# A change to a kernel

A Trainium2 kernel in raw Bass. Each change is traced through the code before it is run; then its result is given, and at the end why.

## The inputs

From the reference program:

~~~python
kernel_name = 'mk_metaformer_d2_conv_nchw512_r4_cc1b7e'
~~~

The reference program's inputs, by name, type and shape:

~~~text
x: float32 [2, 128, 64, 64]
L0_conv_w1: float32 [128, 1, 64, 1]
L0_conv_w2: float32 [128, 1, 1, 64]
L0_conv_g1: float32 [128]
L0_conv_b1: float32 [128]
L0_conv_g2: float32 [128]
L0_conv_b2: float32 [128]
L0_conv_lw1: float32 [256, 128]
L0_conv_lb1: float32 [256]
L0_conv_lw2: float32 [128, 256]
L0_conv_lb2: float32 [128]
L0_ffn_Wr: float32 [8, 128]
L0_ffn_br: float32 [8]
L0_ffn_W1: float32 [8, 128, 512]
L0_ffn_b1: float32 [8, 512]
L0_ffn_W2: float32 [8, 512, 128]
L0_ffn_b2: float32 [8, 128]
L1_conv_w1: float32 [8, 128]
L1_conv_b1: float32 [8]
L1_conv_w2: float32 [128, 8]
L1_conv_b2: float32 [128]
L1_ffn_gate_w: float32 [128, 8]
L1_ffn_gate_b: float32 [8]
L1_ffn_w1: float32 [8, 128, 512]
L1_ffn_b1: float32 [8, 512]
L1_ffn_w2: float32 [8, 512, 128]
L1_ffn_b2: float32 [8, 128]
~~~

## The kernel

This version passes the check below. Parts that the changes do not touch are left out, as marked.

~~~python
from contextlib import ExitStack, contextmanager
import numpy as np
import concourse.bass as bass
from concourse import mybir
ALU = mybir.AluOpType
ACT = mybir.ActivationFunctionType
AX = mybir.AxisListType
F32 = mybir.dt.float32
BF16 = mybir.dt.bfloat16
I32 = mybir.dt.int32
U32 = mybir.dt.uint32
P = 128
IMAGES, SIDE = 2, 64
TOKENS = SIDE * SIDE
BLOCKS = TOKENS // P
GROUP = 4
GROUPS = BLOCKS // GROUP
EXPERTS, CHOICES, HIDDEN = 8, 2, 512
CHUNKS = HIDDEN // P
PAIRS = CHOICES * TOKENS
SLOTS = 256
HALVES = SLOTS // P
TILES = (PAIRS - EXPERTS) // SLOTS + EXPERTS
EMPTY = 2 * PAIRS
RING = 4
KERNELS = 7
UNITS = 4
BIAS = CHUNKS + 1
PEEL = 7
AHEAD = 4
# ... lines 31 to 42 stand in the diff
    def __init__(self, sem=None, eng=None, start=0):
        self.sem, self.eng, self.n, self.x = sem, eng, start, None
    def value(self, back=0):
        n = self.n - back
        return n if self.x is None else self.x + n
    def step(self, ins=None):
        self.n += 1
        if ins is not None:
            ins.then_inc(self.sem, 1)
    def wait(self, back=0):
        self.eng.wait_ge(self.sem, self.value(back))
# ... lines 54 to 63 left out
class Tile:
    def __init__(self, unit, j, i=None):
        self.s, self.i = unit * TILES + j, i
        run = next(r for r in RUNS if unit in r)
        self.first, self.last = run[0] * TILES, (run[-1] + 1) * TILES - 1
        self.loop_unit, self.loop_at = unit, j
    def at(self, d=0):
# ... lines 71 to 118 left out
def build(nc, x, L0_conv_w1, L0_conv_w2, L0_conv_g1, L0_conv_b1, L0_conv_g2, L0_conv_b2, L0_conv_lw1, L0_conv_lb1,
# ... lines 120 to 122 left out
    with ExitStack() as ctx:
        def sb(name, shape, dt=F32):
            return ctx.enter_context(nc.sbuf_tensor(name, shape, dt))
        def ps(name, shape, dt=F32):
            return ctx.enter_context(nc.psum_tensor(name, shape, dt))
        def sem(name):
            return ctx.enter_context(nc.semaphore(name))
        xn_rows = [nc.dram_tensor(f"xn_rows{u}", [TOKENS, P], F32).ap() for u in range(UNITS)]
        y_rows = [nc.dram_tensor(f"y_rows{u}", [PAIRS, P], F32).ap() for u in range(UNITS)]
# ... lines 132 to 137 stand in the diff
        before = sb("before", [P, P], BF16)
        lane = sb("lane", [P, P, BLOCKS], BF16)
        block_no = sb("block_no", [P, TILES * HALVES, BLOCKS], BF16)
        tile_no = sb("tile_no", [P, TILES])
        expert_no = sb("expert_no", [P, EXPERTS])
# ... lines 143 to 147 left out
        conv_w = sb("conv_w", [P, 2, SIDE])
# ... lines 149 to 157 left out
        bias = [sb(f"bias{l}", [P, BIAS, EXPERTS]) for l in range(2)]
# ... lines 159 to 165 left out
        mix_b2 = sb("mix_b2", [P, 1])
        stats = sb("stats", [P, BLOCKS, 6])
# ... lines 168 to 173 stand in the diff
        dots = sb("dots", [P, IMAGES])
        gates = sb("gates", [P, 5, IMAGES])
# ... lines 176 to 189 left out
        n_tiles = sb("n_tiles", [P, 4, EXPERTS])
# ... lines 191 to 198 left out
        lines = shared[:, 12 * P:14 * P].rearrange("p (k b s) -> p k b s", k=2, b=IMAGES)
        hot_block = sb("hot_block", [P, 2, TILES * HALVES, BLOCKS], BF16)
        place_b = sb("place_b", [P, 2, BLOCKS], BF16)
        tile_cmp = sb("tile_cmp", [P, TILES, EXPERTS])
        tile_e = sb("tile_e", [P, TILES])
        rows_f = sb("rows_f", [P, 2, TILES * HALVES])
        bias_mul = sb("bias_mul", [P, TILES, EXPERTS])
# ... lines 206 to 211 stand in the diff
        mix_hot = sb("mix_hot", [P, 3, KERNELS])
        g_slot = sb("g_slot", [P, RING, HALVES], U32)
        s_slot = sb("s_slot", [P, RING, HALVES], U32)
        b_slot = sb("b_slot", [P, 2, BIAS])
# ... lines 216 to 226 left out
        turn_ps = ps("turn_ps", [P, 2, 512])
        acc_ps = ps("acc_ps", [P, 512])
        s_par = sem("params_loaded")
        s_x = [[sem(f"image{b}_part{q}_loaded") for q in range(2)] for b in range(IMAGES)]
        s_const = sem("constants_made")
# ... lines 232 to 234 left out
        s_freed = [sem(f"turn_bank{i}_freed") for i in range(2)]
        s_acc = sem("acc_bank_filled")
        s_acc_free = sem("acc_bank_freed")
        s_ready = sem("vector_result_for_tensor")
        s_ln = sem("normalised_group_for_tensor")
# ... lines 240 to 248 stand in the diff
        s_gath = [sem(f"gathered{i}") for i in range(RING)]
        s_w = [sem(f"weights_loaded{i}") for i in range(RING)]
# ... lines 251 to 256 left out
        s_yr_ps = sem("out_rows_turned")
        s_yr_sb = sem("out_rows_copied")
# ... lines 259 to 265 stand in the diff
        W2 = [L0_ffn_W2, L1_ffn_w2]
        small = [
            (conv_w[:, 0, :], L0_conv_w1.rearrange("c a h b -> c (a h b)")),
            (conv_w[:, 1, :], L0_conv_w2.rearrange("c a b w -> c (a b w)")),
# ... lines 270 to 287 left out
            (mix_w1[:, :], L1_conv_w1),
            (mix_w2[:, :], L1_conv_w2),
# ... lines 290 to 296 stand in the diff
            def load_weights(t, d):
                unit, at = t.at(d)
                layer, i = divmod(unit, IMAGES)
                if t.old(d - RING):
                    sp.wait_ge(s_y_ps, t.done(d - RING))
# ... lines 302 to 307 left out
            def store_normalised(u):
                sp.wait_ge(s_xn, u + 1)
                sp.dma_start(xn_rows[u].rearrange("(p t) c -> p t c", t=BLOCKS), work_tok[0]) \
                    .then_inc(s_xn_st[u], 16)
            def load_outputs(u):
                last = Tile(u, TILES - 1)
                for d in range(RING):
                    sp.wait_ge(s_scat[last.slot(RING, -d)], last.landed(-d, HALVES))
# ... lines 316 to 334 stand in the diff
            for b in range(IMAGES):
                for q in range(2):
                    h = TOKENS // 2
                    sp.dma_start(state[b][:, q * h:(q + 1) * h],
                                 x[b].rearrange("c h w -> c (h w)")[:, q * h:(q + 1) * h]).then_inc(s_x[b][q], 16)
                if b == 0:
                    for to, source in small:
                        sp.dma_start(to, source).then_inc(s_par, 16)
# ... lines 343 to 359 stand in the diff
                               pattern=[[P, IMAGES], [-1, IMAGES], [1, P]], channel_multiplier=-2).then_inc(s_const, 1)
            pool.memset(resets[:, :, 0:1], 0.0).then_inc(s_const, 1)
            pool.iota(lane[:], [[1, P], [0, BLOCKS]], base=0, channel_multiplier=0, **big).then_inc(s_const, 1)
            pool.iota(block_no[:], [[1, TILES * HALVES], [0, BLOCKS]], base=0, channel_multiplier=0, **big).then_inc(s_const, 1)
            pool.iota(tile_no[:], [[1, TILES]], base=0, channel_multiplier=0, **big).then_inc(s_const, 1)
            pool.iota(row_hi[:], [[TOKENS, CHOICES]], base=0, channel_multiplier=BLOCKS, **big).then_inc(s_const, 1)
            pool.iota(row_lo[:], [[1, BLOCKS]], base=1, channel_multiplier=0, **big).then_inc(s_const, 1)
# ... lines 367 to 372 stand in the diff
                pool.sem_inc(s_begun, 1)
                for h in range(HALVES):
                    pool.indirect_dma_start(xg[:, s, h, :], None, xn_rows[t.at(d)[0]],
                                            bass.IndirectOffsetOnAxis(ap=g_slot[:, s, h:h + 1], axis=0)) \
                        .then_inc(s_gath[s], 16)
            def scatter(t, d):
                s = t.slot(RING, d)
                pool.wait_ge(s_yr_sb, t.done(d))
                pool.sem_inc(s_begun, 1)
# ... lines 382 to 386 left out
            for u in range(UNITS):
                if begins_run(u):
                    pool.wait_ge(s_xn_st[u], 16)
                    for d in range(AHEAD - 1):
                        gather(Tile(u, 0), d)
                def step(t):
                    if t.has(AHEAD - 1):
                        if t.i is None and t.at(AHEAD - 1) == (u + 1, 0):
                            pool.wait_ge(s_xn_st[u + 1], 16)
                        gather(t, AHEAD - 1)
                    if t.has(-2):
                        scatter(t, -2)
                tile_steps(pool, u, step, plan(u))
# ... lines 400 to 417 stand in the diff
                               .rearrange("p a h -> p (a h)"), ACT.Copy).then_inc(s_g_idx, 1)
            def copy_x(t, d):
# ... lines 420 to 422 left out
                act.activation(xT[:, t.slot(2, d), :], xT_ps[:, 0:SLOTS], ACT.Copy).then_inc(s_xt_sb, 1)
            def activate(t):
                s = t.slot(2)
# ... lines 426 to 431 stand in the diff
                func = ACT.Gelu if unit // IMAGES else ACT.Gelu_apprx_tanh
                for c in range(CHUNKS):
                    if c % 2 == 0:
                        act.wait_ge(s_h_ps, t.done(0, 2, c // 2 + 1))
                    ins = act.activation(hT[:, s, c, :], h_ps[c // 2][:, c % 2, :], func, bias=b_slot[:, s, c:c + 1])
                    if c % 2:
                        ins.then_inc(s_h_sb, 1)
# ... lines 439 to 445 left out
            def copy_rows(t, d):
                s = t.slot(RING, d)
                unit, at = t.at(d)
                if t.old(d - RING):
                    act.wait_ge(s_scat[s], t.landed(d - RING, HALVES))
# ... lines 451 to 453 left out
                act.activation(yr[:, s, :, :], yr_ps[:, 0:HALVES, :], ACT.Copy).then_inc(s_yr_sb, 1)
            def route_slots(u):
                act.wait_ge(s_exp_in, 2 + u)
                act.activation(prob[:], za[:], ACT.Exp).then_inc(s_exp, 1)
# ... lines 458 to 465 stand in the diff
            def last_turn(b):
# ... lines 467 to 480 stand in the diff
                    if t.has(0):
                        activate(t)
                    if t.has(-1):
                        copy_y(t, -1)
# ... lines 485 to 501 stand in the diff
        def _(pe):
            used = [0]
            def use():
                n = used[0]
                used[0] += 1
                pe.wait_ge(s_freed[n % 2], n // 2 + 1)
                return turn_ps[:, n % 2, :]
            def turn_blocks(source, group, to_tokens=True):
                bank = use()
                for k in range(GROUP):
                    t = group * GROUP + k
                    mm = pe.transpose(bank[:, k * P:(k + 1) * P], source(t), ident[:])
                mm.then_inc(s_turned, 1)
            def channel(b):
                return lambda t: state[b][:, t * P:(t + 1) * P]
# ... lines 517 to 522 left out
            def route_turn(u):
                layer, b = divmod(u, IMAGES)
                pe.wait_ge(s_state, u + 1)
                pe.wait_ge(s_acc_free, 2 * u + 1)
# ... lines 527 to 530 left out
            def route_slots(u):
# ... lines 532 to 536 left out
            def route_invert(u):
                pe.wait_ge(s_acc_free, 2 * u + 2)
                n = TILES * HALVES
                for k in range(CHOICES):
                    pe.wait_ge(s_hot, u * CHOICES + k + 1)
# ... lines 542 to 545 left out
                    mm.then_inc(s_hot_used, 1)
# ... lines 547 to 550 left out
            def turn_x(t, d):
                pe.wait_ge(s_gath[t.slot(RING, d)], t.landed(d, HALVES))
# ... lines 553 to 585 left out
            def mix_turn(b):
                turn_back(lambda t: work_tok[0][:, t, :])
                turn_back(lambda t: tok[b][:, t, :])
            def mix_score(b):
                wait_ready()
                bank = use()
                pe.matmul(bank[0:EXPERTS, 0:1], mix_w1T[:], gap[:], start=True, stop=True).then_inc(s_turned, 1)
# ... lines 593 to 595 left out
            def last_turn(b):
                turn_back(lambda t: tok[b][:, t, :])
            def tiles(u):
                if begins_run(u):
                    turn_x(Tile(u, 0), 0)
                def step(t):
                    if t.has(1):
                        turn_x(t, 1)
                    if t.has(0):
                        up(t)
                    if t.has(-1):
                        down(t, -1)
                    if t.has(-2):
                        turn_y(t, -2)
# ... lines 610 to 616 stand in the diff
                pe.transpose(bank[:, j * P:(j + 1) * P], lw1[:, j, :], ident[:])
                mm = pe.transpose(bank[:, (2 + j) * P:(3 + j) * P], lw2[:, j, :], ident[:])
# ... lines 619 to 628 left out
            for layer in range(2):
# ... lines 630 to 647 stand in the diff
                for b in range(IMAGES):
# ... lines 649 to 663 left out
            pe.transpose(bank[0:IMAGES, 0:P], gates[:, 1, :], ident[:]).then_inc(s_turned, 1)
            wait_ready()
            bank = use()
            pe.transpose(bank[:, 0:IMAGES], soft[:, 2, :], ident[0:IMAGES, 0:IMAGES]).then_inc(s_turned, 1)
            route_turn(0)
            route_slots(0)
            route_invert(0)
            for u in range(UNITS):
                tiles(u)
        @block.vector
        def _(dve):
            own = Count(s_own, dve)
            turned = Count(s_turned, dve)
            def op(ins):
                own.step(ins)
                own.wait()
            def read(n=None):
                bank = turned.n % 2
                turned.step()
                turned.wait()
                return turn_ps[:, bank, :]
# ... lines 685 to 691 left out
            def moments(st, n, m, v, tmp, eps):
# ... lines 693 to 695 left out
                op(dve.scalar_tensor_tensor(tmp, tmp, 0.25, tmp, ALU.mult, ALU.mult))
                op(dve.tensor_tensor(v, st[:, :, 2], st[:, :, 5], ALU.add))
                op(dve.scalar_tensor_tensor(v, v, 1.0 / (2 * n), tmp, ALU.mult, ALU.add))
                op(dve.tensor_scalar(v, v, eps, None, ALU.add))
# ... lines 700 to 741 stand in the diff
            dve.tensor_copy(lw2T.rearrange("p a j -> p (a j)"), bank[:, 2 * P:4 * P]).then_inc(s_freed[(turned.n - 1) % 2], 1)
            bank = read()
# ... lines 744 to 746 left out
            for layer in range(2):
                at = 3 * P + layer * EXPERTS
                op(dve.tensor_copy(bias[layer][:, CHUNKS, :], bank[:, at:at + EXPERTS]))
            for layer in range(2):
                ins = dve.tensor_copy(bias[layer][:, 0:CHUNKS, :], bias1[layer][:].rearrange("p e c -> p c e"))
            ins.then_inc(s_freed[(turned.n - 1) % 2], 1)
            op(dve.tensor_reduce(router_sum[:], router[:], AX.X, ALU.add))
            op(dve.tensor_scalar(router_sum[:], router_sum[:], -1.0 / P, None, ALU.mult))
            dve.tensor_scalar(router[:, 0, :], router[:, 0, :], router_sum[:, 0:1], None, ALU.add)
# ... lines 756 to 772 stand in the diff
            rsqrt(var[:, 0:2], rstd[:, 0:2], tmp_s[:, 0:2])
            op(dve.tensor_tensor(line_mul[:], gamma[:], rstd[:, 0:2], ALU.mult))
            op(dve.tensor_tensor(line_add[:], mean[:, 0:2], line_mul[:], ALU.mult))
# ... lines 776 to 781 left out
            dve.tensor_reduce(dots[:], lines[:, 0, :, :], AX.X, ALU.add).then_inc(s_ready, 1)
            bank = read()
            op(dve.tensor_copy(gates[:, 0, :], bank[:, 0:IMAGES]))
            dve.sem_inc(s_freed[(turned.n - 1) % 2], 1)
            dve.sem_inc(s_ready, 1)
# ... lines 787 to 789 left out
            dve.sem_inc(s_ready, 1)
            dve.sem_inc(s_freed[(turned.n - 1) % 2], 1)
            bank = read()
            op(dve.tensor_scalar(gates[:, 1, :], bank[:, 0:IMAGES], lb2[:], None, ALU.add))
            dve.sem_inc(s_ready, 1)
            dve.sem_inc(s_freed[(turned.n - 1) % 2], 1)
# ... lines 796 to 798 left out
            dve.tensor_scalar(soft_s[:, 1:2], soft_s[:, 0:1], -1.0, None, ALU.mult).then_inc(s_exp_in, 1)
# ... lines 800 to 802 left out
            dve.sem_inc(s_ready, 1)
            dve.sem_inc(s_freed[(turned.n - 1) % 2], 1)
            bank = read()
            op(dve.tensor_copy(gates[:, 2, :], bank[:, 0:IMAGES]))
            dve.sem_inc(s_freed[(turned.n - 1) % 2], 1)
            def gate(b):
                dve.scalar_tensor_tensor(state[b][:], work[b][:], gates[:, 2, b:b + 1], state[b][:],
                                         ALU.mult, ALU.add).then_inc(s_state, 1)
# ... lines 811 to 814 left out
            def route(u):
                layer, b = divmod(u, IMAGES)
                hot = u % 2
                full = [P, BLOCKS, EXPERTS]
# ... lines 819 to 824 stand in the diff
                dve.sem_inc(s_acc_free, 1)
                op(dve.tensor_tensor(z[:], z[:], bc(router_b[:, layer, :].unsqueeze(1), full), ALU.add))
                op(dve.tensor_reduce(top[:, 0, :], z[:], AX.X, ALU.max))
                op(dve.tensor_tensor(za[:], z[:], bc(top[:, 0, :].unsqueeze(2), full), ALU.subtract))
                dve.sem_inc(s_exp_in, 1)
# ... lines 830 to 840 left out
                dve.sem_inc(s_freed[(turned.n - 1) % 2], 1)
                bank = read()
                op(dve.tensor_copy(total[:].rearrange("p e t -> p (e t)"), bank[:, 0:EXPERTS * BLOCKS]))
                dve.sem_inc(s_freed[(turned.n - 1) % 2], 1)
# ... lines 845 to 851 left out
                op(dve.tensor_tensor_scan(n_tiles[:, 2, :], n_tiles[:, 1, :], n_tiles[:, 0, :], 0.0, ALU.mult, ALU.add))
                op(dve.tensor_tensor(n_tiles[:, 3, :], n_tiles[:, 2, :], n_tiles[:, 0, :], ALU.subtract))
                op(dve.tensor_scalar(n_tiles[:, 3, :], n_tiles[:, 3, :], float(SLOTS), None, ALU.mult))
# ... lines 855 to 860 stand in the diff
                    op(dve.tensor_copy(place_i[:, 0, :], place[:, 0, :]))
                    op(dve.tensor_scalar(place_i[:, 1, :], place_i[:, 0, :], P - 1, None, ALU.bitwise_and))
# ... lines 863 to 868 stand in the diff
                    dve.tensor_tensor(hot_lane, lane[:], bc(place_b[:, 0, :].unsqueeze(1), [P, P, BLOCKS]),
                                      ALU.is_equal)
                    op(dve.tensor_tensor(hot_block[:, 0, :, :], block_no[:],
                                         bc(place_b[:, 1, :].unsqueeze(1), [P, n, BLOCKS]), ALU.is_equal))
                    op(dve.tensor_tensor(hot_block[:, 1, :, :], hot_block[:, 0, :, :],
# ... lines 874 to 883 stand in the diff
                op(dve.tensor_tensor(prob[:], prob[:], bc(top[:, 2, :].unsqueeze(2), full), ALU.mult))
                for k in range(CHOICES):
                    op(dve.tensor_tensor(za[:], prob[:], chosen[:, k, :, :].rearrange("p e t -> p t e"), ALU.mult))
                    op(dve.tensor_reduce(share[b][:, k, :], za[:], AX.X, ALU.add))
                if layer == 0:
                    op(dve.tensor_tensor(top[:, 3, :], share[b][:, 0, :], share[b][:, 1, :], ALU.add))
# ... lines 890 to 923 stand in the diff
                                                       share[b][:, k, t:t + 1], tok[b][:, t, :], ALU.mult, ALU.add)
                        if last and t % GROUP == GROUP - 1:
                            ins.then_inc(s_ln, 1)
                    if not last:
                        op(ins)
            def mix(b):
                for t in range(BLOCKS):
                    ins = dve.bn_stats(stats[:, t, :], tok[b][:, t, :])
# ... lines 932 to 945 stand in the diff
                dve.sem_inc(s_ready, 1)
                bank = read()
                op(dve.tensor_scalar(mix_s[:, 0:1], bank[:, 0:1], mix_b2[:], 0.0, ALU.add, ALU.max))
                dve.sem_inc(s_freed[(turned.n - 1) % 2], 1)
# ... lines 950 to 953 left out
                op(dve.tensor_scalar(mix_hot[:, 0, :], step_no[:], mix_s[:, 1:2], mix_s[:, 3:4], ALU.is_equal, ALU.mult))
                op(dve.tensor_scalar(mix_hot[:, 1, :], step_no[:], -1.0, mix_s[:, 1:2], ALU.add, ALU.is_equal))
# ... lines 956 to 978 stand in the diff
                route(b)
            dve.sem_inc(s_buf, 1)
            for b in range(IMAGES):
                combine(b)
                mix(b)
                dve.sem_inc(s_buf, 1)
# ... lines 985 to 992 stand in the diff
        'L0_conv_lb1', 'L0_conv_lw2', 'L0_conv_lb2', 'L0_ffn_Wr', 'L0_ffn_br', 'L0_ffn_W1', 'L0_ffn_b1', 'L0_ffn_W2',
# ... lines 994 to 1008 left out
~~~

## The check

Each version is built for the chip and then run in the instruction-level simulator with its race detector on. The run must end, and the outputs must be finite and agree with the reference within bounds. A version can fail by a data race, a semaphore race, a deadlock, NaN or inf, wrong values, a read of memory that it has not written, or a refusal by the build. The simulator fills memory that was never written with NaN and refuses most reads of bytes that still belong to an earlier tile.

## Change 1, to the kernel above

~~~diff
--- before.py
+++ after.py
@@ -31,12 +31,12 @@
 TURNS = (TILES - AHEAD - PEEL) // RING
 RUNS = [(0, 1), (2,), (3,)]
 WHEN = [
-    [(7, "route_turn", 1), (11, "route_slots", 1), (15, "route_store", 1), (15, "route_invert", 1)],
-    [(3, "outputs", 0), (15, "mix_turn", 0), (19, "mix_score", 0), (39, "outputs", 1), (39, "route_turn", 2),
-     (39, "route_slots", 2), (39, "route_store", 2), (39, "route_invert", 2)],
-    [(7, "mix_turn", 1), (11, "mix_score", 1), (31, "route_turn", 3), (39, "route_slots", 3),
-     (39, "route_store", 3), (39, "route_invert", 3)],
-    [(0, "outputs", 2), (11, "last_turn", 0), (15, "last_store", 0), (39, "outputs", 3), (39, "last_turn", 1),
+    [(7, "route_turn", 1), (7, "route_slots", 1), (11, "route_rows", 1), (11, "route_store", 1), (11, "route_invert", 1)],
+    [(3, "outputs", 0), (7, "mix_turn", 0), (11, "mix_score", 0), (39, "outputs", 1), (39, "route_turn", 2),
+     (39, "route_slots", 2), (39, "route_rows", 2), (39, "route_store", 2), (39, "route_invert", 2)],
+    [(3, "mix_turn", 1), (7, "mix_score", 1), (31, "route_turn", 3), (31, "route_slots", 3),
+     (35, "route_rows", 3), (35, "route_store", 3), (35, "route_invert", 3)],
+    [(0, "outputs", 2), (7, "last_turn", 0), (7, "last_store", 0), (39, "outputs", 3), (39, "last_turn", 1),
      (39, "last_store", 1)],
 ]
 class Count:
@@ -132,6 +132,7 @@
         state = [sb(f"state{b}", [P, TOKENS]) for b in range(IMAGES)]
         tok = [sb(f"tok{b}", [P, BLOCKS, P]) for b in range(IMAGES)]
         work = [sb(f"work{i}", [P, TOKENS]) for i in range(3)]
+        tok_flat = [t[:].rearrange("p t c -> p (t c)") for t in tok]
         work_tok = [w[:].rearrange("p (t c) -> p t c", t=BLOCKS) for w in work]
         ident = sb("ident", [P, P])
         ones = sb("ones", [P, P], BF16)
@@ -168,6 +169,7 @@
         mean = sb("mean", [P, BLOCKS])
         rstd = sb("rstd", [P, BLOCKS])
         var = sb("var", [P, BLOCKS])
+        shift = sb("shift", [P, BLOCKS])
         tmp_s = sb("tmp_s", [P, BLOCKS])
         line_mul = sb("line_mul", [P, 2])
         line_add = sb("line_add", [P, 2])
@@ -206,6 +208,7 @@
         tile_expert = [sb(f"tile_expert{i}", [P, TILES], I32) for i in range(2)]
         tile_rows = [sb(f"tile_rows{i}", [P, TILES, 2, HALVES]) for i in range(2)]
         tile_bias = [sb(f"tile_bias{i}", [P, TILES, BIAS]) for i in range(2)]
+        gap_parts = sb("gap_parts", [P, GROUPS])
         gap = sb("gap", [P, 1])
         mix_h = sb("mix_h", [EXPERTS, 1])
         mix_s = sb("mix_s", [P, 4])
@@ -240,9 +243,14 @@
         s_state = sem("state_for_tensor")
         s_exp_in = sem("exp_input_ready")
         s_exp = sem("exp_done")
+        s_stats = sem("token_statistics_ready")
+        s_mul = sem("products_with_conv_weights_made")
+        s_mul_used = sem("work2_product_summed")
         s_xn = sem("normalised_rows_ready")
         s_xn_st = [sem(f"normalised_rows_stored{u}") for u in range(UNITS)]
-        s_table = sem("tile_tables_ready")
+        s_experts = sem("tile_experts_ready")
+        s_rows = sem("tile_rows_ready")
+        s_biases = sem("tile_biases_ready")
         s_hot = sem("one_hots_ready")
         s_hot_used = sem("one_hots_used")
         s_g_idx = sem("gather_rows_set")
@@ -259,7 +267,7 @@
         s_scat = [sem(f"scattered{i}") for i in range(RING)]
         s_begun = sem("indirect_dmas_begun")
         s_buf = sem("work_buffers_free")
-        s_y_in = [sem(f"expert_rows_loaded{u}") for u in range(UNITS)]
+        s_y_in = [[sem(f"outputs{u}_choice{k}_loaded") for k in range(CHOICES)] for u in range(UNITS)]
         s_out = sem("image_out_ready")
         s_done = sem("output_stored")
         W1 = [L0_ffn_W1, L1_ffn_w1]
@@ -290,7 +298,10 @@
             (mix_b1[:, :], L1_conv_b1.rearrange("(c a) -> c a", a=1)),
             (mix_b2[:, :], L1_conv_b2.rearrange("(c a) -> c a", a=1)),
         ]
-        CONSTS = 14
+        IDENT, CONSTS = 2, 16
+        def banks_read(eng, n):
+            for i in range(2):
+                eng.wait_ge(s_freed[i], (n + 1 - i) // 2 + 1)
         block = ctx.enter_context(nc.Block())
         @block.sync
         def _(sp):
@@ -316,19 +327,21 @@
                 sp.wait_ge(s_buf, u + 1)
                 for k in range(CHOICES):
                     sp.dma_start(work_tok[1 + k], y_rows[u].rearrange("(k p t) c -> k p t c", k=CHOICES, t=BLOCKS)[k]) \
-                        .then_inc(s_y_in[u], 16)
+                        .then_inc(s_y_in[u][k], 16)
             def store_image(b):
-                sp.wait_ge(s_out, b + 1)
-                sp.dma_start(out[b].rearrange("c h w -> c (h w)"), state[b][:]).then_inc(s_done, 16)
+                for q in range(2):
+                    half = slice(q * TOKENS // 2, (q + 1) * TOKENS // 2)
+                    sp.wait_ge(s_out, 2 * b + q + 1)
+                    sp.dma_start(out[b].rearrange("c h w -> c (h w)")[:, half], state[b][:, half]).then_inc(s_done, 16)
             def weights(u):
                 if begins_run(u):
-                    sp.wait_ge(s_table, u + 1)
+                    sp.wait_ge(s_experts, u + 1)
                     for d in range(AHEAD - 1):
                         load_weights(Tile(u, 0), d)
                 def step(t):
                     if t.has(AHEAD - 1):
                         if t.i is None and t.at(AHEAD - 1) == (u + 1, 0):
-                            sp.wait_ge(s_table, u + 2)
+                            sp.wait_ge(s_experts, u + 2)
                         load_weights(t, AHEAD - 1)
                 tile_steps(sp, u, step, plan(u, route_store=store_normalised, outputs=load_outputs,
                                              last_store=store_image))
@@ -343,17 +356,18 @@
             store_normalised(0)
             for u in range(UNITS):
                 weights(u)
-            sp.wait_ge(s_done, 16 * IMAGES)
+            sp.wait_ge(s_done, 16 * 2 * IMAGES)
         @block.gpsimd
         def _(pool):
             big = dict(allow_small_or_imprecise_dtypes=True)
             pool.memset(ident[:], 0.0).then_inc(s_const, 1)
+            pool.wait_ge(s_const, 1)
+            pool.affine_select(out=ident[:], in_=ident[:], compare_op=ALU.not_equal, fill=1.0, base=0,
+                               pattern=[[-1, P]], channel_multiplier=1).then_inc(s_const, 1)
             pool.memset(ones[:], 1.0).then_inc(s_const, 1)
             pool.memset(spread, 0.0).then_inc(s_const, 1)
             pool.memset(resets[:], 1.0).then_inc(s_const, 1)
-            pool.wait_ge(s_const, 4)
-            pool.affine_select(out=ident[:], in_=ident[:], compare_op=ALU.not_equal, fill=1.0, base=0,
-                               pattern=[[-1, P]], channel_multiplier=1).then_inc(s_const, 1)
+            pool.wait_ge(s_const, IDENT + 3)
             pool.affine_select(out=before[:], in_=ones[:], compare_op=ALU.is_ge, fill=0.0, base=-1,
                                pattern=[[1, P]], channel_multiplier=-1).then_inc(s_const, 1)
             pool.affine_select(out=spread, in_=spread, compare_op=ALU.not_equal, fill=1.0, base=0,
@@ -367,6 +381,18 @@
             pool.iota(rank_no[:], [[-1, EXPERTS]], base=EXPERTS, channel_multiplier=0, **big).then_inc(s_const, 1)
             pool.iota(expert_no[:], [[1, EXPERTS]], base=0, channel_multiplier=0, **big).then_inc(s_const, 1)
             pool.iota(step_no[:], [[1, KERNELS]], base=0, channel_multiplier=0, **big).then_inc(s_const, 1)
+            for b in range(IMAGES):
+                banks_read(pool, 2 * IMAGES * GROUPS - (GROUPS if b == 0 else 0) + (3 if b else 0))
+                if b == 0:
+                    pool.wait_ge(s_par, 16 * len(small))
+                img = work[b][:].rearrange("p (h w) -> p h w", h=SIDE)
+                by_h, by_w = (m.rearrange("p (h w) -> p h w", h=SIDE) for m in (tok_flat[b], work[2][:]))
+                pool.tensor_tensor(by_h, img, conv_w[:, 0, :].unsqueeze(2).to_broadcast([P, SIDE, SIDE]), ALU.mult) \
+                    .then_inc(s_mul, 1)
+                if b:
+                    pool.wait_ge(s_mul_used, b)
+                pool.tensor_tensor(by_w, img, conv_w[:, 1, :].unsqueeze(1).to_broadcast([P, SIDE, SIDE]), ALU.mult) \
+                    .then_inc(s_mul, 1)
             def gather(t, d):
                 s = t.slot(RING, d)
                 pool.wait_ge(s_g_idx, t.done(d))
@@ -400,18 +426,21 @@
         @block.scalar
         def _(act):
             turned = Count(s_turned, act)
-            def copy_turned(to, source=lambda bank: bank):
-                for g in range(1, GROUPS, 2):
-                    turned.step()
-                    s = turned.n % 2
-                    turned.step()
-                    turned.wait()
-                    act.activation(to(g), source(turn_ps[:, s, :]), ACT.Copy).then_inc(s_freed[s], 1)
+            def next_bank():
+                s = turned.n % 2
+                turned.step()
+                turned.wait()
+                return s, turn_ps[:, s, :]
             def to_tokens(b):
-                copy_turned(lambda g: tok[b][:, g * GROUP:(g + 1) * GROUP, :],
-                            lambda bank: bank.rearrange("p (t c) -> p t c", t=GROUP))
-            def to_channels(dst):
-                copy_turned(lambda g: dst[:, g * 512:(g + 1) * 512])
+                for g in range(GROUPS):
+                    s, bank = next_bank()
+                    act.activation(tok[b][:, g * GROUP:(g + 1) * GROUP, :], bank.rearrange("p (t c) -> p t c", t=GROUP),
+                                   ACT.Copy).then_inc(s_freed[s], 1)
+            def to_channels(dst, sums=None):
+                for g in range(GROUPS):
+                    s, bank = next_bank()
+                    more = {} if sums is None else dict(accum_out=sums[:, g:g + 1])
+                    act.activation(dst[:, g * 512:(g + 1) * 512], bank, ACT.Copy, **more).then_inc(s_freed[s], 1)
             def set_gather(t, d):
                 unit, at = t.at(d)
                 act.activation(g_slot[:, t.slot(RING, d), :], tile_rows[unit % 2][:, bass.ds(at, 1), 0, :]
@@ -426,6 +455,8 @@
                 unit, at = t.at()
                 if t.old(-2):
                     act.wait_ge(s_y_sb, t.done(-2))
+                if t.i is None and at == 0:
+                    act.wait_ge(s_biases, unit + 1)
                 act.activation(b_slot[:, s, :], tile_bias[unit % 2][:, bass.ds(at, 1), :]
                                .rearrange("p a n -> p (a n)"), ACT.Copy).then_inc(s_bias, 1)
                 act.wait_ge(s_bias, t.done())
@@ -458,8 +489,16 @@
                 turned.n += 2
             def route_turn(u):
                 to_tokens(u % IMAGES)
+            def route_rows(u):
+                if u:
+                    act.wait_ge(s_xn_st[u - 1], 16)
+                act.wait_ge(s_stats, u + 1)
+                for t in range(BLOCKS):
+                    ins = act.activation(work_tok[0][:, t, :], tok[u % IMAGES][:, t, :], ACT.Identity,
+                                         bias=shift[:, t:t + 1], scale=rstd[:, t:t + 1])
+                ins.then_inc(s_xn, 1)
             def mix_turn(b):
-                to_channels(work[1])
+                to_channels(work[1], gap_parts)
                 to_channels(state[b])
             def mix_score(b):
                 turned.n += 2
@@ -467,14 +506,14 @@
                 to_channels(state[b])
             def tiles(u):
                 if begins_run(u):
-                    act.wait_ge(s_table, u + 1)
+                    act.wait_ge(s_rows, u + 1)
                     for d in range(AHEAD):
                         set_gather(Tile(u, 0), d)
                     copy_x(Tile(u, 0), 0)
                 def step(t):
                     if t.has(AHEAD):
                         if t.i is None and t.at(AHEAD) == (u + 1, 0):
-                            act.wait_ge(s_table, u + 2)
+                            act.wait_ge(s_rows, u + 2)
                         set_gather(t, AHEAD)
                     if t.has(1):
                         copy_x(t, 1)
@@ -485,17 +524,19 @@
                     if t.has(-2):
                         copy_rows(t, -2)
                 tile_steps(act, u, step, plan(u, route_turn=route_turn, route_slots=route_slots, mix_turn=mix_turn,
-                                              mix_score=mix_score, last_turn=last_turn))
-            turned.n += 3
+                                              route_rows=route_rows, mix_score=mix_score, last_turn=last_turn))
             for b in range(IMAGES):
                 to_tokens(b)
-                to_channels(work[b])
+            to_channels(work[0])
+            turned.n += 3
+            to_channels(work[1])
             act.wait_ge(s_exp_in, 1)
             act.activation(soft[:, 1, :], soft[:, 0, :], ACT.Exp, bias=soft_s[:, 1:2], accum_out=soft_s[:, 2:3]) \
                 .then_inc(s_exp, 1)
             turned.n += 5
             route_turn(0)
             route_slots(0)
+            route_rows(0)
             for u in range(UNITS):
                 tiles(u)
         @block.tensor
@@ -610,7 +651,19 @@
                 tile_steps(pe, u, step, plan(u, route_turn=route_turn, route_slots=route_slots,
                                              route_invert=route_invert, mix_turn=mix_turn, mix_score=mix_score,
                                              last_turn=last_turn))
-            pe.wait_ge(s_const, CONSTS + 2)
+            ln = [0]
+            def turn_back(source, groups=range(GROUPS)):
+                for g in groups:
+                    ln[0] += 1
+                    pe.wait_ge(s_ln, ln[0])
+                    turn_blocks(source, g)
+            pe.wait_ge(s_const, IDENT)
+            for b in range(IMAGES):
+                for g in range(GROUPS):
+                    if g % (GROUPS // 2) == 0:
+                        pe.wait_ge(s_x[b][g // (GROUPS // 2)], 16)
+                    turn_blocks(channel(b), g)
+            turn_back(lambda t: tok[0][:, t, :])
             pe.wait_ge(s_par, 16 * len(small))
             bank = use()
             for j in range(2):
@@ -630,18 +683,8 @@
                 mm = pe.transpose(bank[:, layer * EXPERTS:(layer + 1) * EXPERTS], router[:, layer, :],
                                   ident[0:EXPERTS, 0:EXPERTS])
             mm.then_inc(s_turned, 1)
-            ln = [0]
-            def turn_back(source, groups=range(GROUPS)):
-                for g in groups:
-                    ln[0] += 1
-                    pe.wait_ge(s_ln, ln[0])
-                    turn_blocks(source, g)
-            for b in range(IMAGES):
-                for g in range(GROUPS):
-                    if g % (GROUPS // 2) == 0:
-                        pe.wait_ge(s_x[b][g // (GROUPS // 2)], 16)
-                    turn_blocks(channel(b), g)
-                turn_back(lambda t: tok[b][:, t, :])
+            turn_back(lambda t: tok[1][:, t, :])
+            pe.wait_ge(s_const, CONSTS)
             wait_ready()
             bank = use()
             for row in range(IMAGES):
@@ -700,42 +743,33 @@
             def token_stats(eps):
                 moments(stats[:], P // 2, mean[:], var[:], tmp_s[:], eps)
                 rsqrt(var[:], rstd[:], tmp_s[:])
-            def copied(n=None):
-                for i in range(2):
-                    dve.wait_ge(s_freed[i], (turned.n + 1 - i) // 2 + 1)
             def to_tokens(b):
                 for g in range(GROUPS):
                     s = turned.n % 2
-                    if g % 2 == 0:
-                        dve.tensor_copy(tok[b][:, g * GROUP:(g + 1) * GROUP, :],
-                                        read().rearrange("p (t c) -> p t c", t=GROUP)).then_inc(s_freed[s], 1)
-                    else:
-                        turned.step()
+                    turned.step()
                     dve.wait_ge(s_freed[s], (turned.n - 1) // 2 + 2)
                     for t in range(g * GROUP, (g + 1) * GROUP):
                         ins = dve.bn_stats(stats[:, t, :], tok[b][:, t, :])
                 op(ins)
-            def to_channels(dst):
-                for g in range(0, GROUPS, 2):
-                    s = turned.n % 2
-                    dve.tensor_copy(dst[:, g * 512:(g + 1) * 512], read()).then_inc(s_freed[s], 1)
-                    turned.step()
-                copied()
-            def normalise(src, dst, signal):
+            def to_channels(groups=GROUPS):
+                turned.n += groups
+                banks_read(dve, turned.n)
+            def normalise(src, dst):
                 for g in range(GROUPS):
                     for t in range(g * GROUP, (g + 1) * GROUP):
                         ins = dve.tensor_scalar(dst[:, t, :], src[:, t, :], mean[:, t:t + 1], rstd[:, t:t + 1],
                                                 ALU.subtract, ALU.mult)
-                    if signal:
-                        ins.then_inc(s_ln, 1)
-                if not signal:
-                    op(ins)
+                    ins.then_inc(s_ln, 1)
             def bc(ap, shape):
                 return ap.to_broadcast(shape)
             for i in range(2):
                 dve.sem_inc(s_freed[i], 1)
             dve.sem_inc(s_acc_free, 1)
-            dve.wait_ge(s_const, CONSTS + 2)
+            to_tokens(0)
+            turned.n += GROUPS
+            token_stats(1e-6)
+            normalise(tok[0], tok[0])
+            turned.n += GROUPS
             dve.wait_ge(s_par, 16 * len(small))
             bank = read()
             dve.tensor_copy(lw1T.rearrange("p a j -> p (a j)"), bank[:, 0:2 * P])
@@ -756,17 +790,18 @@
             dve.tensor_scalar(router[:, 1, :], router[:, 1, :], router_sum[:, 1:2], None, ALU.add).then_inc(s_ready, 1)
             bank = read()
             dve.tensor_copy(routerT[:].rearrange("p l e -> p (l e)"), bank[:, 0:2 * EXPERTS]).then_inc(s_freed[(turned.n - 1) % 2], 1)
+            turned.n -= 2 * GROUPS + 3
+            to_tokens(1)
+            token_stats(1e-6)
+            normalise(tok[1], tok[1])
+            turned.n += 2 * GROUPS + 3
             for b in range(IMAGES):
-                to_tokens(b)
-                token_stats(1e-6)
-                normalise(tok[b], tok[b], True)
-                to_channels(work[b])
-                img = work[b][:].rearrange("p (h w) -> p h w", h=SIDE)
-                mul = work[2][:].rearrange("p (h w) -> p h w", h=SIDE)
-                op(dve.tensor_tensor(mul, img, bc(conv_w[:, 0, :].unsqueeze(2), [P, SIDE, SIDE]), ALU.mult))
-                op(dve.tensor_reduce(lines[:, 0, b, :], mul.rearrange("p h w -> p w h"), AX.X, ALU.add))
-                op(dve.tensor_tensor(mul, img, bc(conv_w[:, 1, :].unsqueeze(1), [P, SIDE, SIDE]), ALU.mult))
-                op(dve.tensor_reduce(lines[:, 1, b, :], mul, AX.X, ALU.add))
+                for k in range(2):
+                    product = (tok_flat[b] if k == 0 else work[2][:]).rearrange("p (h w) -> p h w", h=SIDE)
+                    dve.wait_ge(s_mul, 2 * b + k + 1)
+                    op(dve.tensor_reduce(lines[:, k, b, :], product.rearrange("p h w -> p w h") if k == 0 else product,
+                                         AX.X, ALU.add))
+                dve.sem_inc(s_mul_used, 1)
             for k in range(2):
                 op(dve.bn_stats(stats[:, k, :], lines[:, k, :, :].rearrange("p b s -> p (b s)")))
             moments(stats[:, 0:2, :], SIDE, mean[:, 0:2], var[:, 0:2], tmp_s[:, 0:2], 1e-5)
@@ -819,6 +854,8 @@
                 ranks = bc(rank_no[:].unsqueeze(1), full)
                 to_tokens(b)
                 token_stats(1e-5)
+                op(dve.scalar_tensor_tensor(shift[:], mean[:], -1.0, rstd[:], ALU.mult, ALU.mult))
+                dve.sem_inc(s_stats, 1)
                 dve.wait_ge(s_acc, u + 1)
                 op(dve.tensor_tensor(z[:], acc_ps[:, 0:BLOCKS * EXPERTS].rearrange("p (t e) -> p t e", e=EXPERTS),
                                      bc(rstd[:].unsqueeze(2), full), ALU.mult))
@@ -855,6 +892,13 @@
                 op(dve.tensor_tensor(upto[:], upto[:], total[:], ALU.subtract))
                 op(dve.tensor_tensor(upto[:], upto[:], prefix[:], ALU.add))
                 op(dve.tensor_tensor(upto[:], upto[:], bc(n_tiles[:, 3, :].unsqueeze(2), [P, EXPERTS, BLOCKS]), ALU.add))
+                def tile_experts():
+                    op(dve.tensor_tensor(tile_cmp[:], bc(n_tiles[:, 2, :].unsqueeze(1), [P, TILES, EXPERTS]),
+                                         bc(tile_no[:].unsqueeze(2), [P, TILES, EXPERTS]), ALU.is_le))
+                    op(dve.tensor_reduce(tile_e[:], tile_cmp[:], AX.X, ALU.add))
+                    op(dve.tensor_scalar(tile_e[:], tile_e[:], float(EXPERTS - 1), None, ALU.min))
+                    op(dve.tensor_copy(tile_expert[hot][:], tile_e[:]))
+                    dve.sem_inc(s_experts, 1)
                 for k in range(CHOICES):
                     op(dve.tensor_tensor(total[:], upto[:], chosen[:, k, :, :], ALU.mult))
                     op(dve.tensor_reduce(place[:, 0, :], total[:].rearrange("p e t -> p t e"), AX.X, ALU.add))
@@ -863,6 +907,8 @@
                     op(dve.tensor_scalar(place_i[:, 2, :], place_i[:, 0, :], P.bit_length() - 1, None,
                                          ALU.logical_shift_right))
                     op(dve.tensor_copy(place_b[:], place_i[:, 1:3, :]))
+                    if k:
+                        tile_experts()
                     if u or k:
                         dve.wait_ge(s_hot_used, u * CHOICES + k)
                     n = TILES * HALVES
@@ -874,10 +920,26 @@
                                          bc(row_lo[:].unsqueeze(1), [P, n, BLOCKS]), ALU.mult))
                     dve.tensor_scalar(hot_block[:, 0, :, :], hot_block[:, 0, :, :], row_hi[:, k:k + 1], None,
                                       ALU.mult).then_inc(s_hot, 1)
-                if u:
-                    dve.wait_ge(s_xn_st[u - 1], 16)
-                normalise(tok[b], work_tok[0], False)
-                dve.sem_inc(s_xn, 1)
+                dve.wait_ge(s_hot_used, (u + 1) * CHOICES)
+                n = TILES * HALVES
+                op(dve.tensor_copy(rows_f[:, 0:2, :], acc_ps[:, 0:2 * n].rearrange("p (a q) -> p a q", a=2)))
+                dve.sem_inc(s_acc_free, 1)
+                op(dve.tensor_tensor(rows_f[:, 0, :], rows_f[:, 0, :], rows_f[:, 1, :], ALU.add))
+                op(dve.tensor_scalar(rows_f[:, 1, :], rows_f[:, 0, :], 0.0, float(EMPTY), ALU.is_equal, ALU.mult))
+                op(dve.scalar_tensor_tensor(rows_f[:, 0, :], rows_f[:, 0, :], -1.0, rows_f[:, 1, :], ALU.add, ALU.add))
+                op(dve.tensor_copy(tile_rows[hot][:, :, 1, :], rows_f[:, 0, :].rearrange("p (j h) -> p j h", h=HALVES)))
+                op(dve.tensor_scalar(rows_f[:, 1, :], rows_f[:, 0, :], float(TOKENS), -float(TOKENS), ALU.is_ge, ALU.mult))
+                op(dve.tensor_tensor(rows_f[:, 1, :], rows_f[:, 1, :], rows_f[:, 0, :], ALU.add))
+                op(dve.tensor_scalar(tile_rows[hot][:, :, 0, :], rows_f[:, 1, :].rearrange("p (j h) -> p j h", h=HALVES),
+                                     float(TOKENS - 1), None, ALU.min))
+                dve.sem_inc(s_rows, 1)
+                op(dve.tensor_tensor(tile_cmp[:], bc(tile_e[:].unsqueeze(2), [P, TILES, EXPERTS]),
+                                     bc(expert_no[:].unsqueeze(1), [P, TILES, EXPERTS]), ALU.is_equal))
+                for c in range(BIAS):
+                    op(dve.tensor_tensor(bias_mul[:], tile_cmp[:],
+                                         bc(bias[layer][:, c, :].unsqueeze(1), [P, TILES, EXPERTS]), ALU.mult))
+                    op(dve.tensor_reduce(tile_bias[hot][:, :, c], bias_mul[:], AX.X, ALU.add))
+                dve.sem_inc(s_biases, 1)
                 dve.wait_ge(s_exp, u + 2)
                 op(dve.tensor_reduce(top[:, 2, :], prob[:], AX.X, ALU.add))
                 op(dve.reciprocal(top[:, 2, :], top[:, 2, :]))
@@ -890,34 +952,10 @@
                     op(dve.reciprocal(top[:, 3, :], top[:, 3, :]))
                     op(dve.tensor_tensor(share[b][:], share[b][:], bc(top[:, 3, :].unsqueeze(1), [P, CHOICES, BLOCKS]),
                                          ALU.mult))
-                op(dve.tensor_tensor(tile_cmp[:], bc(n_tiles[:, 2, :].unsqueeze(1), [P, TILES, EXPERTS]),
-                                     bc(tile_no[:].unsqueeze(2), [P, TILES, EXPERTS]), ALU.is_le))
-                op(dve.tensor_reduce(tile_e[:], tile_cmp[:], AX.X, ALU.add))
-                op(dve.tensor_scalar(tile_e[:], tile_e[:], float(EXPERTS - 1), None, ALU.min))
-                op(dve.tensor_copy(tile_expert[hot][:], tile_e[:]))
-                op(dve.tensor_tensor(tile_cmp[:], bc(tile_e[:].unsqueeze(2), [P, TILES, EXPERTS]),
-                                     bc(expert_no[:].unsqueeze(1), [P, TILES, EXPERTS]), ALU.is_equal))
-                for c in range(BIAS):
-                    op(dve.tensor_tensor(bias_mul[:], tile_cmp[:],
-                                         bc(bias[layer][:, c, :].unsqueeze(1), [P, TILES, EXPERTS]), ALU.mult))
-                    op(dve.tensor_reduce(tile_bias[hot][:, :, c], bias_mul[:], AX.X, ALU.add))
-                dve.wait_ge(s_hot_used, (u + 1) * CHOICES)
-                n = TILES * HALVES
-                op(dve.tensor_copy(rows_f[:, 0:2, :], acc_ps[:, 0:2 * n].rearrange("p (a q) -> p a q", a=2)))
-                dve.sem_inc(s_acc_free, 1)
-                op(dve.tensor_tensor(rows_f[:, 0, :], rows_f[:, 0, :], rows_f[:, 1, :], ALU.add))
-                op(dve.tensor_scalar(rows_f[:, 1, :], rows_f[:, 0, :], 0.0, float(EMPTY), ALU.is_equal, ALU.mult))
-                op(dve.scalar_tensor_tensor(rows_f[:, 0, :], rows_f[:, 0, :], -1.0, rows_f[:, 1, :], ALU.add, ALU.add))
-                op(dve.tensor_copy(tile_rows[hot][:, :, 1, :], rows_f[:, 0, :].rearrange("p (j h) -> p j h", h=HALVES)))
-                op(dve.tensor_scalar(rows_f[:, 1, :], rows_f[:, 0, :], float(TOKENS), -float(TOKENS), ALU.is_ge, ALU.mult))
-                op(dve.tensor_tensor(rows_f[:, 1, :], rows_f[:, 1, :], rows_f[:, 0, :], ALU.add))
-                op(dve.tensor_scalar(tile_rows[hot][:, :, 0, :], rows_f[:, 1, :].rearrange("p (j h) -> p j h", h=HALVES),
-                                     float(TOKENS - 1), None, ALU.min))
-                dve.sem_inc(s_table, 1)
             def combine(u):
                 b = u % IMAGES
-                dve.wait_ge(s_y_in[u], 16 * CHOICES)
                 for k in range(CHOICES):
+                    dve.wait_ge(s_y_in[u][k], 16)
                     last = k == CHOICES - 1 and u >= IMAGES
                     for t in range(BLOCKS):
                         ins = dve.scalar_tensor_tensor(tok[b][:, t, :], work_tok[1 + k][:, t, :],
@@ -932,14 +970,20 @@
                 op(ins)
                 token_stats(1e-6)
                 dve.wait_ge(s_xn_st[1 + b], 16)
-                normalise(tok[b], work_tok[0], True)
-                to_channels(work[1])
+                normalise(tok[b], work_tok[0])
                 for g in range(GROUPS):
                     ap = tok[b][:, g * GROUP:(g + 1) * GROUP, :]
                     dve.tensor_tensor(ap, ap, work_tok[0][:, g * GROUP:(g + 1) * GROUP, :], ALU.add).then_inc(s_ln, 1)
-                to_channels(state[b])
-                op(dve.tensor_reduce(gap[:], work[1][:], AX.X, ALU.add))
+                to_channels()
+                op(dve.tensor_reduce(gap[:], gap_parts[:], AX.X, ALU.add))
                 dve.tensor_scalar(gap[:], gap[:], 1.0 / TOKENS, None, ALU.mult).then_inc(s_ready, 1)
+                pool_in = work[1][:].rearrange("p (h w) -> p h w", h=SIDE)
+                across = work[2][:].rearrange("p (h w) -> p h w", h=SIDE)
+                last, edge = SIDE - 1, SIDE - 2
+                def grow_across(k):
+                    dve.tensor_tensor(across[:, :, 1:last], pool_in[:, :, 0:edge], pool_in[:, :, 2:SIDE], ALU.max)
+                    op(dve.tensor_copy(across[:, :, 0:SIDE:last], pool_in[:, :, 1:last:edge - 1]))
+                grow_across(1)
                 bank = read()
                 op(dve.tensor_scalar(mix_h[:], bank[0:EXPERTS, 0:1], mix_b1[:], 0.0, ALU.add, ALU.max))
                 dve.sem_inc(s_freed[(turned.n - 1) % 2], 1)
@@ -956,23 +1000,17 @@
                 op(dve.tensor_scalar(mix_hot[:, 1, :], mix_hot[:, 1, :], mix_s[:, 2:3], None, ALU.mult))
                 op(dve.tensor_tensor(mix_hot[:, 0, :], mix_hot[:, 0, :], mix_hot[:, 1, :], ALU.add))
                 op(dve.scalar_tensor_tensor(state[b][:], work[1][:], mix_hot[:, 0, 0:1], state[b][:], ALU.mult, ALU.add))
-                pool_in = work[1][:].rearrange("p (h w) -> p h w", h=SIDE)
-                across = work[2][:].rearrange("p (h w) -> p h w", h=SIDE)
-                last, edge = SIDE - 1, SIDE - 2
-                def grow(k):
-                    dve.tensor_tensor(across[:, :, 1:last], pool_in[:, :, 0:edge], pool_in[:, :, 2:SIDE], ALU.max)
-                    op(dve.tensor_copy(across[:, :, 0:SIDE:last], pool_in[:, :, 1:last:edge - 1]))
-                    if k == 1:
+                for k in range(1, KERNELS):
+                    if k > 1:
+                        grow_across(k)
+                    else:
                         op(dve.tensor_tensor(across, across, pool_in, ALU.max))
                     dve.tensor_tensor(pool_in[:, 1:last, :], across[:, 0:edge, :], across[:, 2:SIDE, :], ALU.max)
                     op(dve.tensor_copy(pool_in[:, 0:SIDE:last, :], across[:, 1:last:edge - 1, :]))
                     if k == 1:
                         op(dve.tensor_tensor(pool_in, across, pool_in, ALU.max))
-                    ins = dve.scalar_tensor_tensor(state[b][:], work[1][:], mix_hot[:, 0, k:k + 1], state[b][:],
-                                                   ALU.mult, ALU.add)
-                    op(ins)
-                for k in range(1, KERNELS):
-                    grow(k)
+                    op(dve.scalar_tensor_tensor(state[b][:], work[1][:], mix_hot[:, 0, k:k + 1], state[b][:],
+                                                ALU.mult, ALU.add))
                 dve.sem_inc(s_state, 1)
             for b in range(IMAGES):
                 gate(b)
@@ -985,8 +1023,9 @@
                 route(2 + b)
             for b in range(IMAGES):
                 combine(2 + b)
-                to_channels(state[b])
-                dve.sem_inc(s_out, 1)
+                for _ in range(2):
+                    to_channels(GROUPS // 2)
+                    dve.sem_inc(s_out, 1)
                 if b == 0:
                     dve.sem_inc(s_buf, 1)
 _INS = ['x', 'L0_conv_w1', 'L0_conv_w2', 'L0_conv_g1', 'L0_conv_b1', 'L0_conv_g2', 'L0_conv_b2', 'L0_conv_lw1',
~~~

### Trace

1. Hunks in order.
- `WHEN`: actions move earlier; `route_rows` is new.
- New `tok_flat`, `shift`, `gap_parts`. New semaphores `s_stats`, `s_mul`, `s_mul_used`, `s_experts`, `s_rows`, `s_biases`; `s_y_in` is split per choice.
- `IDENT, CONSTS = 2, 16`, and `banks_read` on `s_freed`.
- SP: half-image stores, `s_done` at 64, new table waits.
- Pool: ident first; products with `conv_w` into `tok_flat[b]` and `work[2]`.
- ACT: copies every turn bank, runs `route_rows`, sums into `gap_parts`.
- PE: images first, then tok0, parameters, tok1.
- DVE: to_tokens/to_channels only count; `turned.n` is shifted by hand; tables are reordered; `mix` is rewritten; the last store is split.

2. Start-up bank numbers. GROUPS = 8. PE uses 0..7 (image 0), 8..15 (image 1), 16..23 (tok0), 24..26 (parameters), 27..34 (tok1). ACT takes 0..15, 16..23, `turned.n += 3`, then 27..34, ending at 35. DVE has 8 after to_tokens(0), 16, then 24. Three reads give 27, `-= 2 * GROUPS + 3` gives 8, to_tokens(1) gives 16, and `+= 19` gives 35. All three engines agree. PE use 24 needs `s_freed[0]` at 13, which comes from ACT's copy of bank 22, so no cycle appears.

3. Does Pool overwrite tok[0] too early? `banks_read(pool, 24)` waits for `s_freed[0]` >= 13 and `s_freed[1]` >= 13. Twelve uses of each bank plus the initial one give exactly that, so PE has read tok[0] and work[0] is full. For b = 1, n = 35 asks for 19 and 18, which are 18 and 17 uses plus one. `s_par` covers conv_w. `s_mul_used` >= 1 protects work[2]. DVE waits for `s_mul` at 1, 2, 3, 4. Both operands are SBUF fp32, so GPSIMD may take them.

4. Constants. The increments are: ident 2, three memsets to 5 (`IDENT + 3` = 5), before 6, spread 7, resets 8, lane, block_no, tile_no, row_hi, row_lo, rank_no, expert_no, step_no, making 16. DVE lost its `s_const` wait. PE waits for 16 before the next turned bank that DVE reads, so DVE's later uses are ordered behind that wait.

5. Final store. `to_channels(4)` twice gives 8 banks, and PE's last_turn makes 8. `s_out` is awaited at 2b+q+1, over columns 0..2047 and 2048..4095. Four stores give 64. These counts agree.

6. Who still reads rstd in `route_rows`? ACT reads `shift` and `rstd` after `s_stats`. For u = 0, the next writer waits for ACT's later bank copies. For u = 1, SP waited for `s_xn` >= 2 before it loaded outputs 0, and combine(0) waits for those, so mix(0) is ordered. For u = 2, SP's list in unit 1 has `(39, "outputs", 1)` before `(39, "route_store", 2)`. So `s_y_in[1]` can fill without `s_xn` >= 3. DVE then runs route(2), combine(1) and mix(1), whose `token_stats(1e-6)` writes rstd before `dve.wait_ge(s_xn_st[1 + b], 16)`.

7. Does the drain of unit 1 order this? tile_steps is not printed. In unit 3, `(39, "last_turn", 1)` needs combine(3), which needs the scatter of the last tile and so ACT's copy_rows. Had action 39 preceded the drain, the passing code would deadlock, so it follows the drain. ACT's route_rows(2) therefore comes after everything that outputs 1 needs. DVE's wait `s_exp` >= 4 is met by route_slots(2), also before route_rows(2). No printed wait orders ACT's rstd reads before mix(1)'s rstd write. This is an unordered write after read, although in time ACT is likely to finish first.

8. Bank count inside `mix`. PE's mix_turn does `turn_back` of work_tok[0] and `turn_back` of tok[b]: 16 uses. ACT does `to_channels(work[1], gap_parts)` and `to_channels(state[b])`: 16. The old DVE code called to_channels twice: 16. The new DVE code removes `to_channels(work[1])` and keeps one `to_channels()` with the default 8. Could another line add the missing 8? The hunk is contiguous from `normalise(tok[b], work_tok[0])` through the adds, `to_channels()`, gap and `grow_across(1)` to `bank = read()`. Nothing adds them.

9. Run mix(0) with N uses beforehand. PE makes N..N+7 from work_tok, N+8..N+15 from tok, and mix_score at N+16. DVE's `to_channels()` sets turned.n = N+8 and waits only for the first eight copies. So gap_parts is complete and the gap value is right. Then `read()` picks bank N%2 (parity is unchanged by 8) and waits for `s_turned` >= N+9, which the first tok group satisfies. The intended value was N+17. DVE's `bank[0:EXPERTS, 0:1]` read is therefore unordered with PE's writes of N+10, N+12, N+14 and N+16 into that bank, and with ACT's copies from it. The PSUM page of the Trainium skill says two engines in one bank and quadrant at once collide, reads against reads included.

10. What follows is also broken. `dve.sem_inc(s_freed[...], 1)` can land while ACT is still freeing the tok banks, so PE's `use()` can be met by the wrong increment. `state[b]` is read and written by DVE's scalar_tensor_tensor with no wait for ACT's eight copies into it. Later to_tokens waits are eight uses short as well. Slow grow_across passes may hide the overlap in time, but nothing orders the accesses.

11. Forecast. The start-up order, Pool products, constants and last store hold. The first fault met is in mix(0): the DVE count is short by eight, so its PSUM read is unordered with PE's writes. The semaphore fault on `s_freed` comes just after that read. The rstd race in mix(1) would come later. Wrong values would only follow from these, so a data race is expected first.

Verdict before the run: it fails with a data race (chance of passing: 4 in 100).

### Result

The version failed with a data race.

~~~text
RaceCondition: Single-core race (core 0)
READ(work0) without proper synchronization with prior op WRITE(work0) which is DVE instruction #599, but this READ is only synchronized with DVE instructions through #598.
Prior Instruction I-8784 : DVE TensorScalarPtr wait:S[normalised_rows_stored1]>=16 out=[dt.float32@work0_set:[[4096, 128], [1, 128]]] in=[dt.float32@tok0_set:[[4096, 128], [1, 128]], dt.float32@mean_set:[[32, 128], [1, 1]], dt.float32@rstd_set:[[32, 128], [1, 1]]] op0=AluOpType.subtract reverse0=False op1=AluOpType.mult reverse1=False apply_transpose=False is_tensor_scalar_addr=False is_scalar_tensor_tensor=False is_tensor_tensor_scan=False negate_second_output=False 
Current Instruction I-8816 : DVE TensorTensor out=[dt.float32@tok0_set:[[4096, 128], [1, 512]]] in=[dt.float32@tok0_set:[[4096, 128], [1, 512]], dt.float32@work0_set:[[4096, 128], [1, 512]]] op=AluOpType.add  update:S[normalised_group_for_tensor]++1
~~~

## Trying a fix

Step 8 noticed the deleted call, but not this consequence. Prior I-8784, DVE #599, carries the `s_xn_st` wait, so it is the first of `normalise`'s 32 writes into work0. I-8816, 32 numbers later, is the first add, reading 512 work0 columns. `normalise` only raises `s_ln`; DVE never waits for it. Formerly `to_channels(work[1])` closed that gap: PE waited for `s_ln`, ACT freed the banks and DVE waited for `s_freed`. Deleting it removed this chain and eight counts. One `to_channels()` before the adds supplies both; an own-count wait would leave `turned` short. Step 6's slip is separate: mix(1) writes `rstd` before waiting for `s_xn_st[2]`, although ACT's route_rows(2) may still read it. That wait must precede `token_stats`.

~~~diff
--- before.py
+++ after.py
@@ -969,7 +969,8 @@
                     ins = dve.bn_stats(stats[:, t, :], tok[b][:, t, :])
                 op(ins)
+                dve.wait_ge(s_xn_st[1 + b], 16)
                 token_stats(1e-6)
-                dve.wait_ge(s_xn_st[1 + b], 16)
                 normalise(tok[b], work_tok[0])
+                to_channels()
                 for g in range(GROUPS):
                     ap = tok[b][:, g * GROUP:(g + 1) * GROUP, :]
~~~

The restored call orders all normalised writes before the adds and gives 16 banks per mix, matching PE and ACT, so `read()` takes the score bank. The moved wait puts ACT's `rstd` reads before mix(1)'s write. It adds no cycle: DVE signals nothing between the two positions and already waited there. The remaining risk is a later fault, such as in the left-out `plan` order or the reordered tables. A pass is likely. Chance of passing: 85 in 100.

The patched version passed the check.

The pass confirms that with the added `to_channels()`, two in all, and the moved wait the check finds no fault. The version was not run on a chip, and no run tested the moved wait alone. The fault is cured with more order than needed: the adds wait for all eight copies, giving up that overlap. Corrections: "ACT freed the banks" formerly held for odd groups; DVE copied even ones. "DVE signals nothing": `op` raises `s_own`, awaited by DVE itself.

## Why change 1 failed

The rule comes from the message, and the Trainium skill's VectorE page agrees: the DRAIN does not make a same-engine read-after-write safe. Before the change, the waits in `read()` and `copied()` stood between the writes and the adds.

On a chip the reported pair is likely harmless. The same page measured that one intervening DVE op removes the stale read, and 7 to 28 stand between a group's last write and its add. The eight-bank shortfall is different: DVE's read of `turn_ps` is unordered with PE's later writes and can harm a chip (not run).

The trace in hindsight. Right outcome, wrong first fault: the run stopped at the unsynchronised read of work0, which no step examined.

Step 8 decided the forecast. It found the removed `to_channels(work[1])` but recounted only banks (8 against 16), not the waits that went with it. That shortfall is real; the patched version calls `to_channels()` twice.

Step 11 is false: "The first fault met is in mix(0): the DVE count is short by eight". The first is the add after normalise, ahead of that `read()`. Step 1 is too broad in two places: ACT copies only the banks of `to_tokens` and `to_channels`, and DVE's functions of those names still wait on `s_freed`.

The rstd race of steps 6 and 7 leaned on the left-out `tile_steps`. The patched version lacks it, since `s_xn_st[1 + b]` is awaited before `token_stats(1e-6)`. The runs do not settle whether the failing version had it.

To carry over. When a change removes a call that waits on other engines, list the write and read pairs it stood between, those of one engine as well as those of two, and check that each still has a wait that orders it as well as a right counter.
